# A change to a kernel

A Trainium2 kernel in raw Bass. Each change is traced through the code before it is run; then its result is given, and at the end why.

## The inputs

The reference program's inputs, by name, type and shape:

~~~text
x: float32 [4, 512, 512]
fside_BxSx1_0: float32 [4, 512, 1]
cond_2048: float32 [4, 512]
L1_cond_W_emb: float32 [512, 1024]
L1_cond_b_emb: float32 [1024]
L1_cond_g_norm: float32 [512]
L1_cond_W_qkv: float32 [512, 1536]
L1_cond_g_q: float32 [32]
L1_cond_g_k: float32 [32]
L1_cond_W_out: float32 [512, 512]
L2_cond_W_ih: float32 [512, 1536]
L2_cond_W_hh: float32 [512, 1536]
L2_cond_b_ih: float32 [1536]
L2_cond_b_hh: float32 [1536]
~~~

## The kernel

This version passes the check below. Parts that the changes do not touch are left out, as marked.

~~~python
from contextlib import ExitStack
import itertools
import concourse.bass as bass
from concourse import mybir
from concourse.alu_op_type import AluOpType as ALU
FP32 = mybir.dt.float32
FP16 = mybir.dt.float16
INT32 = mybir.dt.int32
INT16 = mybir.dt.int16
UINT16 = mybir.dt.uint16
ACT = mybir.ActivationFunctionType
AX = mybir.AxisListType
P = 128
B, S, D = 4, 512, 512
NT = S // P
NC = D // P
TOPK = 5120
HEADS = 16
DH = D // HEADS
# ... lines 20 to 24 left out
N_VALUES = S * D
PER = NT * D
HIGH_BITS, LOW_BITS = 15, 16
VECTORS = (("cond", 0, B * NC), ("fside", 16, B * NT), ("b_emb", 32, 2 * NC), ("g_norm", 40, NC),
           ("b_ih", 44, 3 * NC), ("b_hh", 56, 3 * NC))
VEC_ROWS = 68
FIRST_HIGH = B
FIRST_ABOVE = FIRST_HIGH + B * HIGH_BITS
FIRST_LOW = FIRST_ABOVE + B
# ... lines 34 to 39 stand in the diff
STARTS = [sum(LENGTHS[:q]) for q in range(len(LENGTHS))]
CHUNKS = len(LENGTHS)
CHUNK_AT = [(q, ss) for q, length in enumerate(LENGTHS) for ss in range(length)]
HALF_ROW = D // 2
ROW_GROUPS = 2
# ... lines 45 to 51 stand in the diff
row_power row_root row_rms diagonals x_turned normed_turned x_cols x_normed
projected qk_square qk_rows head_power values head_root qk_normed keys_gained
stack_high stack_low stack_turned heads_act heads_dve
scores top neg_top exp probs_turned probs_act probs_dve pv inv_weight inv_spread inv_turned inv_cols out_cols
w_out plus_o plus_w_out
# ... lines 57 to 62 left out
def count_kind(n):
    if n < FIRST_HIGH:
# ... lines 65 to 116 left out
class Kernel:
# ... lines 118 to 121 left out
        self.sem = {n: ctx.enter_context(nc.semaphore(n)) for n in SEMAPHORES}
        self.psum = ctx.enter_context(nc.psum_tensor("psum", [P, 8, 512], FP32))
        self.banks = [self.psum[:, i] for i in range(8)]
# ... lines 125 to 129 left out
    def view(self, region, at_kib, dtype, *shape):
        n = 1
        for s in shape:
            n *= s
        words = n * {FP32: 4, INT32: 4, FP16: 2, INT16: 2, UINT16: 2}[dtype] // 4
        flat = self.regions[region][:, int(at_kib * 256):int(at_kib * 256) + words]
        if dtype is not FP32:
            flat = flat.bitcast(dtype)
        names = " ".join(f"d{i}" for i in range(len(shape)))
        sizes = {f"d{i}": s for i, s in enumerate(shape[1:], 1)}
        return flat.rearrange(f"p ({names}) -> p {names}", **sizes) if len(shape) > 1 else flat
    def small(self, name, *shape, dtype=FP32):
        return self.ctx.enter_context(self.nc.sbuf_tensor(name, [P, *shape], dtype))
    def bank(self, i, *shape, at=0):
        n = 1
        for s in shape:
            n *= s
        names = " ".join(f"d{j}" for j in range(len(shape)))
        sizes = {f"d{j}": s for j, s in enumerate(shape[1:], 1)}
        flat = self.banks[i][:, at:at + n]
        return flat.rearrange(f"p ({names}) -> p {names}", **sizes) if len(shape) > 1 else flat
    def layout(self):
        view, small = self.view, self.small
        self.ident = small("ident", P)
        self.ident16 = small("ident16", P, dtype=FP16)
# ... lines 155 to 160 stand in the diff
        self.cond_rows = view("cond", 0, FP32, B, D)
        self.vec_rows = view("scratch", 0, FP32, P)[0:VEC_ROWS]
        self.vec = small("vec", VEC_ROWS)
        vec = {name: self.vec[:, at:at + n] for name, at, n in VECTORS}
        self.condT = vec["cond"].rearrange("p (b k) -> p b k", k=NC)
        self.fside = vec["fside"].rearrange("p (b t) -> p b t", t=NT)
        self.b_emb = vec["b_emb"]
        self.g_norm = vec["g_norm"]
        self.g_q = small("g_q", DH)
        self.g_k = small("g_k", DH)
        self.b_ih = vec["b_ih"].rearrange("p (g k) -> p g k", k=NC)
        self.b_hh = vec["b_hh"].rearrange("p (g k) -> p g k", k=NC)
        self.w_emb = view("cols", 0, FP32, NC, 2 * D)
        self.w_qkv = view("w_a", 0, FP32, NC, GATES * D)
        self.w_out = view("w_out", 0, FP32, NC, D)
        self.most = small("most", 2)
        self.absmax = small("absmax", 2)
# ... lines 178 to 182 left out
        self.hh = [small(f"hh_{x}", 1) for x in ("absmax", "power", "scale", "unscale")]
# ... lines 184 to 188 left out
        self.logit_scale = small("logit_scale", 1)
        self.minus_logit_scale = small("minus_logit_scale", 1)
# ... lines 191 to 196 stand in the diff
        self.v = view("work", 0, FP32, B, NT, D)
        self.flat = [self.v[:, b].rearrange("p t d -> p (t d)") for b in range(B)]
        self.neg_max, self.total = small("neg_max", B, NT), small("total", B, NT)
        self.row_scale = small("row_scale", B, NT)
        self.keys = view("w_b", 0, INT16, B, PER)
        self.lows = view("w_b", 0, UINT16, B, PER)
        self.halves = [f.bitcast(INT16).rearrange("p (n two) -> p n two", two=2) for f in self.flat]
        self.uhalves = [f.bitcast(UINT16).rearrange("p (n two) -> p n two", two=2) for f in self.flat]
        self.masks = [view("cols", 16 + 4 * b, FP16, PER // P, P) for b in range(B)]
# ... lines 206 to 216 left out
        self.pivot = small("pivot", B)
        self.neg_pivot = small("neg_pivot", B)
        self.eq = view("w_hh", 20, FP16, NT, D)
        self.prefix = view("w_hh", 12, FP32, NT, D)
        self.n_eq = small("n_eq", B, NT)
        self.n_gt = small("n_gt", B)
        self.gt_sign = small("gt_sign", B)
        self.side = [view(*place, FP16, NT, D) for place in (("scratch", 0), ("w_hh", 0), ("w_hh", 4), ("w_hh", 8))]
        self.earlier = small("earlier", B, NT)
        self.quota = small("quota", B, NT)
        self.row_eq = small("row_eq", B)
        self.squares = view("cols", 30, FP32, D)
        self.row_power = small("row_power", B, NT)
        self.row_rms = small("row_rms", B, NT)
        self.xT = view("cols", 0, FP32, NC, B, S)
        self.diagonal = view("work", 24, FP32, NT, P)
        self.qk = view("work", 0, FP32, NT, QK, DH)
        self.sq_qk = view("work", 24, FP32, QK, DH)
        self.stacks_of = [[view("work", 28, FP16, HEADS, 4, DH), view(*place, FP16, HEADS, 4, DH)]
                          for place in (("cond", 0), ("rows", 0), ("rows", 8), ("rows", 16))]
        self.probs = [view("rows", 8 * b, FP32, 4, S) for b in range(B)]
        self.probT = view("work", 0, FP32, HPG, NT, S)
        self.xnT = view("work", 16, FP32, NC, S)
        self.qT = view("scratch", 0, FP16, HEADS, S)
        self.kT = view("w_b", 0, FP16, HEADS, S)
        self.values = view("w_b", 16, FP32, NT, D)
        self.oT = view("cond", 0, FP32, NC, S)
# ... lines 244 to 249 left out
        self.place = view("cond", 0, FP32, B, D)
# ... lines 251 to 262 left out
        self.rows_out = view("w_b", 0, FP32, 4, D)
        self.both = small("both", GATES, NC)
    def slots(self, i):
        return self.bank(i, COPIES, 2, B, 4)
R_BANK, Z_BANK, N_BANK, SIDE_BANK = (0, 3), (1, 4), (2, 5), (6, 7)
# ... lines 268 to 276 stand in the diff
    e.dma_start(k.w_out, k.d_w_out.rearrange("(k p) n -> p k n", p=P)).then_inc(s["w_out_in"], 16)
    e.wait_ge(s["masked"], NT * B)
    for c in range(NC):
        e.dma_start(k.w_hh_raw[:, c], k.d_w_hh[c * P:(c + 1) * P]).then_inc(s["w_hh_in"], 16)
    e.wait_ge(s["projected"], 3 * NT * B)
    e.dma_start(k.w_ih, k.d_w_ih.rearrange("(k p) n -> p k n", p=P)).then_inc(s["w_ih_in"], 16)
    e.wait_ge(s["plus_w_out"], NC * B)
    e.wait_ge(s["w_out"], NC * B)
    e.wait_ge(s["scores"], 2 * len(UNITS) * B)
    e.wait_ge(s["pv"], 2 * NC * B)
    e.dma_start(k.place.rearrange("p b d -> p (b d)"),
                k.d_cond.rearrange("b d -> (b d)").partition_broadcast(P)).then_inc(s["grid_in"], 16)
# ... lines 289 to 299 left out
def pool_program(e, k):
    s = k.sem
    e.memset(k.ident[:], 0.0).then_inc(s["const"], 1)
    e.memset(k.ident16[:], 0.0).then_inc(s["const"], 1)
    e.memset(k.ones[:], 1.0).then_inc(s["const"], 1)
    e.memset(k.ones16[:], 1.0).then_inc(s["const"], 1)
    e.memset(k.zero[:], 0.0).then_inc(s["const"], 1)
    e.wait_ge(s["const"], 5)
    for m in (k.ident, k.ident16):
        e.affine_select(out=m[:], in_=m[:], compare_op=ALU.not_equal, fill=1.0, base=0, pattern=[[-1, P]],
                        channel_multiplier=1).then_inc(s["const"], 1)
# ... lines 311 to 324 stand in the diff
            e.partition_all_reduce(k.hh[0][:], k.hh_chunk_most[:, NC:], P, bass.bass_isa.ReduceOp.max).then_inc(s["absmax"], 1)
        for t in range(NT):
            pool_keys(e, k, b, t)
            if t == 0 and b + 1 < B:
                pool_mask(e, k, b + 1)
# ... lines 330 to 334 left out
        for g in range(NC):
# ... lines 336 to 340 left out
            if b:
                e.wait_ge(s["w_out"], NC * b)
# ... lines 343 to 348 left out
def pool_mask(e, k, b):
    s = k.sem
    for t in range(NT):
        e.wait_ge(s["taken"], 4 * b + t + 1)
        e.wait_ge(s["prefix"], 2 * (4 * b + t) + 1)
        e.tensor_tensor(k.x[:, b, t], k.x[:, b, t], k.eq[:, t], ALU.add).then_inc(s["masked"], 1)
# ... lines 355 to 383 left out
    for half in range(2):
# ... lines 385 to 388 left out
    for half in range(2):
# ... lines 390 to 392 left out
        for half in range(2):
# ... lines 394 to 413 left out
def act_program(e, k):
    s = k.sem
    rows = {"cond": k.d_cond.rearrange("b (k p) -> (b k) p", p=P), "fside": k.d_fside.rearrange("b (t p) o -> (b t) (p o)", p=P),
            "b_emb": k.d_b_emb.rearrange("(k p) -> k p", p=P), "g_norm": k.d_g_norm.rearrange("(k p) -> k p", p=P),
            "b_ih": k.d_b_ih.rearrange("(k p) -> k p", p=P), "b_hh": k.d_b_hh.rearrange("(k p) -> k p", p=P)}
    for name, at, n in VECTORS:
        e.dma_start(k.vec_rows[at:at + n], rows[name]).then_inc(s["side_in"], 16)
    e.dma_start(k.g_q[:], k.d_g_q.partition_broadcast(P)).then_inc(s["small_in"], 16)
    e.dma_start(k.g_k[:], k.d_g_k.partition_broadcast(P)).then_inc(s["small_in"], 16)
    e.wait_ge(s["vec"], 1)
    e.activation(k.vec[:], k.bank(7, VEC_ROWS), ACT.Copy).then_inc(s["vec"], 1)
    for b in range(B):
        e.wait_ge(s["row_max"], b + 1)
        for t in range(NT):
            e.activation(k.v[:, b, t], k.x[:, b, t], ACT.Exp, bias=k.neg_max[:, b, t:t + 1],
# ... lines 429 to 440 stand in the diff
    act_columns(e, k, 0)
    logit_scale = act_register(e, "act_logit_scale", k.logit_scale)
    for b in range(B):
        act_attention(e, k, b, logit_scale)
    act_gru(e, k)
    for i, b in enumerate((0, 2)):
# ... lines 447 to 456 stand in the diff
        b = n % B
        e.wait_ge(s["mask_summed"], n + 1)
        e.activation(k.counts[:, b:b + 1], k.bank(b, 2)[:, 0:1], ACT.Copy).then_inc(s["sum_copied"], 1)
# ... lines 460 to 462 left out
    act_bound(e, k, COUNTS - 1)
def act_way(e, k, n):
# ... lines 465 to 473 left out
    if kind == "above":
        e.activation(k.low_shift[:, col], count, ACT.Identity, bias=k.shift[:, col]).then_inc(s["signed"], 1)
# ... lines 476 to 502 left out
def act_row_roots(e, k, b):
    s = k.sem
    e.wait_ge(s["row_rms"], 2 * b + 1)
    e.activation(k.row_rms[:, b], k.row_rms[:, b], ACT.Sqrt).then_inc(s["row_root"], 1)
def act_columns(e, k, b):
    s = k.sem
    if b == 0:
        e.wait_ge(s["prepared"], 15)
    else:
        e.wait_ge(s["pv"], 2 * NC * b)
    for c in range(NC):
        e.wait_ge(s["normed_turned"], NC * b + c + 1)
        e.activation(k.xnT[:, c], k.bank(2 + c % 2, S), ACT.Identity, scale=k.col_scale[:, c, b:b + 1],
                     bias=k.col_shift[:, c, b:b + 1]).then_inc(s["x_normed"], 1)
def act_take_projected(e, k, b, t):
    s = k.sem
    n = NT * b + t
    if n:
# ... lines 521 to 527 stand in the diff
    e.activation(k.head_power[:, t], k.head_power[:, t], ACT.Sqrt).then_inc(s["head_root"], 1)
def act_stack(e, k, b, t, i):
# ... lines 530 to 532 left out
    src = k.qk[:, t, i * HEADS:(i + 1) * HEADS].unsqueeze(2).broadcast_to([P, HEADS, 2, DH])
# ... lines 534 to 537 left out
    e.activation(hi, src, ACT.Copy).then_inc(s["stack_high"], 1)
def act_turn_stack(e, k, b, t, i):
# ... lines 540 to 542 left out
    if t == i == 0:
        e.wait_ge(s["x_cols"], NC * (b + 1))
    e.activation((k.qT, k.kT)[i][:, 0:8, t * P:(t + 1) * P], to, ACT.Copy).then_inc(s["heads_act"], 1)
# ... lines 546 to 559 left out
def act_divide(e, k, b, g):
    s = k.sem
    e.wait_ge(s["inv_turned"], NC * b + g + 1)
    e.activation(k.oT[:, g], k.bank(7, S), ACT.Copy).then_inc(s["inv_cols"], 1)
def act_attention(e, k, b, logit_scale):
    s = k.sem
    act_take_projected(e, k, b, 0)
    for t in range(1, NT):
# ... lines 568 to 576 left out
        elif t == 1:
            act_row_powers(e, k, b + 1)
        elif t == 2:
            act_row_roots(e, k, b + 1)
# ... lines 581 to 586 stand in the diff
        act_exponentials(e, k, b, n, logit_scale)
    for n, (g, t, pair) in enumerate(UNITS):
        u = len(UNITS) * b + n
# ... lines 590 to 596 left out
        e.activation(k.probT[:, 2 * pair, :, t * P:(t + 1) * P], k.bank(4, NT, P), ACT.Copy).then_inc(s["probs_act"], 1)
        if n + AHEAD < len(UNITS):
# ... lines 599 to 606 left out
def act_put(e, k, st, half):
    s = k.sem
    h = "AB"[half]
    q, ss = CHUNK_AT[st]
# ... lines 611 to 626 left out
def act_take_rows(e, k, i, bank):
# ... lines 628 to 633 left out
    e.activation(k.rows_out[:, slot, part * HALF_ROW:(part + 1) * HALF_ROW], k.bank(bank, HALF_ROW), ACT.Copy).then_inc(s["rows_out"], 1)
def act_hat(e, k, i):
# ... lines 636 to 638 left out
    if second:
        e.wait_ge(s["hat"], 2 * n + 1)
        e.activation(k.sampling[:, b, c], k.away[:, n % 2], ACT.Relu, scale=-1.0, bias=k.ones[:, 0:1]).then_inc(s["hat"], 1)
    else:
        e.wait_ge(s["grid"], 2 * B + b + 1)
        if n > 1:
            e.wait_ge(s["hat"], 2 * n - 2)
# ... lines 646 to 651 stand in the diff
    scale = act_register(e, "act_scale", k.gate_scale)
    e.wait_ge(s["gru_first"], 3)
# ... lines 654 to 656 left out
    for half in range(2):
        act_put(e, k, 0, half)
    for st in range(S):
# ... lines 660 to 676 left out
def act_sigmoid_r(e, k, st, half, unscale):
# ... lines 678 to 680 left out
    e.activation(k.mix[half][:, :, :, 3], k.rz[half][:, 0], ACT.Sigmoid, scale=unscale).then_inc(s[f"rsig{h}"], 1)
def act_give(e, k, st, half, minus_unscale):
# ... lines 683 to 685 left out
    e.activation(k.give[half][:, :, :, 2], k.rz[half][:, 1], ACT.Sigmoid, scale=minus_unscale).then_inc(s[f"give{h}"], 1)
# ... lines 687 to 689 left out
    e.wait_ge(s[f"nline{h}"], st + 1)
    e.activation(k.line[half][:, :, :, 0], k.nline[half][:, :, :, 3], ACT.Tanh, scale=unscale).then_inc(s[f"tanh{h}"], 1)
# ... lines 692 to 698 stand in the diff
    dve_weights(e, k, 1)
    dve_row_max(e, k, 3)
# ... lines 701 to 704 left out
    dve_mask(e, k, 2)
    e.wait_ge(s["diagonal"], 4 * B)
# ... lines 707 to 719 stand in the diff
        dve_attention(e, k, b)
    dve_gru(e, k)
    for b in (1, 3):
        e.wait_ge(s["last_rows"], b + 1)
        e.wait_ge(s[f"out{b}"], 16 * (NT - 1))
        e.tensor_copy(k.rows_out[:, b], k.bank(b, D)).then_inc(s["last_taken_dve"], 1)
def dve_row_max(e, k, b):
    s = k.sem
    e.wait_ge(s[f"x_in{b}"], 16)
    e.tensor_reduce(k.neg_max[:, b], k.x[:, b], AX.X, ALU.max, negate=True).then_inc(s["row_max"], 1)
def dve_weights(e, k, b):
    s = k.sem
    e.wait_ge(s["exp_rows"], 4 * (b + 1))
    e.reciprocal(k.row_scale[:, b], k.total[:, b]).then_inc(s["weighted"], 1)
    e.wait_ge(s["weighted"], 6 * b + 1)
    e.scalar_tensor_tensor(k.row_scale[:, b], k.row_scale[:, b], float(S) ** -0.5, k.fside[:, b],
                           ALU.mult, ALU.mult).then_inc(s["weighted"], 1)
# ... lines 737 to 746 stand in the diff
    e.tensor_tensor(k.gain[:], k.g_q[:], k.g_k[:], ALU.mult).then_inc(done, 1)
    e.wait_ge(s["vec"], 2)
    e.tensor_reduce(k.most[:, 0:1], k.condT.rearrange("p b k -> p (b k)"), AX.X, ALU.max,
# ... lines 750 to 755 stand in the diff
    e.wait_ge(done, 5)
    e.tensor_scalar(k.power[:].bitcast(INT32), k.guarded[:].bitcast(INT32), 0x7F800000, None, ALU.bitwise_and).then_inc(done, 1)
    e.wait_ge(done, 6)
    e.reciprocal(k.inverse[:], k.power[:]).then_inc(done, 1)
    e.wait_ge(done, 7)
    e.tensor_scalar(k.h_unscale[:], k.power[:, 0:1], 2.0 ** -12, None, ALU.mult).then_inc(done, 1)
    e.tensor_scalar(k.h_scale[:], k.inverse[:, 0:1], 2.0 ** 12, None, ALU.mult).then_inc(done, 1)
    e.tensor_scalar(k.gain[:], k.gain[:], k.inverse[:, 1:2], None, ALU.mult).then_inc(done, 1)
    e.tensor_scalar(k.minus_logit_scale[:], k.power[:, 1:2], -float(DH) ** -0.5, None, ALU.mult).then_inc(done, 1)
    e.tensor_scalar(k.logit_scale[:], k.power[:, 1:2], float(DH) ** -0.5, None, ALU.mult).then_inc(done, 1)
    e.wait_ge(done, 12)
def dve_scales(e, k):
    s = k.sem
    done = s["prepared"]
    e.wait_ge(s["sums"], 1)
    e.tensor_tensor(k.emb[:], k.bank(7, 2 * NC, B), k.b_emb.unsqueeze(2).broadcast_to([P, 2 * NC, B]), ALU.add).then_inc(done, 1)
    e.wait_ge(done, 13)
    e.tensor_scalar(k.col_scale[:], k.emb[:, :NC], 1.0, None, ALU.add).then_inc(done, 1)
    e.wait_ge(done, 14)
    e.tensor_tensor(k.col_scale[:], k.col_scale[:], k.g_norm.unsqueeze(2).broadcast_to([P, NC, B]), ALU.mult).then_inc(done, 1)
# ... lines 776 to 788 left out
def dve_search(e, k):
    s = k.sem
    dve_rank(e, k)
    for n in range(FIRST_HIGH, COUNTS):
        dve_mask(e, k, n)
# ... lines 794 to 799 stand in the diff
    e.wait_ge(s["pivot"], 1)
    e.tensor_copy(uwhole[:, :, 0], k.low[:]).then_inc(s["pivot"], 1)
    e.wait_ge(s["pivot"], 3)
    e.tensor_scalar(k.neg_pivot[:], k.pivot[:], -1.0, None, ALU.mult).then_inc(s["pivot"], 1)
def dve_rank(e, k):
# ... lines 805 to 808 left out
    e.tensor_scalar(k.lack[:], clear, -1.0, float(TOPK - N_VALUES) - 0.5, ALU.mult, ALU.add).then_inc(s["ranked"], 1)
    e.tensor_scalar(k.over[:], clear, float(N_VALUES - 2 * TOPK + 1), None, ALU.add).then_inc(s["ranked"], 1)
    e.wait_ge(s["ranked"], 1)
    e.tensor_scalar(k.bound[:], k.enough[:], 2.0, -1.0, ALU.mult, ALU.add).then_inc(s["ranked"], 1)
# ... lines 813 to 815 left out
    e.tensor_tensor(k.shift[:], k.lack[:], k.over[:], ALU.add).then_inc(s["ranked"], 1)
def dve_mask(e, k, n):
# ... lines 818 to 828 left out
    elif kind == "above":
        e.wait_ge(s["bound"], bounds_before(n - B) + 1)
        e.tensor_scalar(k.above[:, col], k.bound[:, col], 0.5, 0.5, ALU.mult, ALU.add).then_inc(s["highs"], 1)
        e.tensor_scalar(k.high[:, col], k.bound[:, col], 0.5, -0.5, ALU.mult, ALU.add).then_inc(s["highs"], 1)
# ... lines 833 to 835 left out
        e.scalar_tensor_tensor(k.lows[:, b], k.keys[:, b], k.high[:, col], k.uhalves[b][:, :, 0],
                               ALU.is_equal, ALU.mult).then_inc(s["lows"], 1)
    elif i == 0:
# ... lines 839 to 847 left out
    e.scalar_tensor_tensor(k.w16[:, c, 0].rearrange("p a n -> p (a n)"), k.w_hh_raw[:, c], k.hh[2][:], k.w_kept[:, c],
                           ALU.mult, ALU.subtract).then_inc(s["w_low"], 1)
def dve_mask_equal(e, k, b):
    s = k.sem
    q = 7 * b + 1
    e.wait_ge(s["gt_sign"], b + 1)
    if b:
        e.wait_ge(s["masked"], NT * b)
    for t in range(NT):
        e.tensor_scalar(k.eq[:, t], k.side[b][:, t], 0.0, 0.0, ALU.is_equal, ALU.add,
                        accum_out=k.n_eq[:, b, t:t + 1]).then_inc(s["equal"], 1)
    e.wait_ge(s["equal"], 4 * (b + 1))
    for t in range(1, NT):
        e.wait_ge(s["quota"], q + t - 1)
        e.tensor_tensor(k.earlier[:, b, t:t + 1], k.earlier[:, b, t - 1:t], k.n_eq[:, b, t - 1:t], ALU.add).then_inc(s["quota"], 1)
    e.wait_ge(s["quota"], q + 3)
    e.tensor_tensor(k.row_eq[:, b:b + 1], k.earlier[:, b, NT - 1:NT], k.n_eq[:, b, NT - 1:NT], ALU.add).then_inc(s["quota"], 1)
    e.wait_ge(s["quota"], q + 4)
    e.tensor_scalar(k.n_gt[:, b:b + 1], k.gt_sign[:, b:b + 1], k.row_eq[:, b:b + 1], float(PER),
                    ALU.subtract, ALU.add).then_inc(s["quota"], 1)
# ... lines 868 to 873 stand in the diff
        e.scalar_tensor_tensor(k.x[:, b, t], k.side[b][:, t], 0.0, k.x[:, b, t], ALU.is_gt, ALU.add).then_inc(s["prefix"], 1)
        e.tensor_tensor_scan(k.prefix[:, t], k.eq[:, t], k.zero[:].broadcast_to([P, D]), 0.0, ALU.add, ALU.add).then_inc(s["prefix"], 1)
def dve_mask_quota(e, k, b):
    s = k.sem
    e.wait_ge(s["places"], b + 1)
    e.tensor_scalar(k.quota[:, b], k.bank(6, B, NT)[:, b], -1.0, float(TOPK), ALU.mult, ALU.add).then_inc(s["quota"], 1)
def dve_mask_taken(e, k, b):
    s = k.sem
    e.wait_ge(s["quota"], 7 * b + 8)
    e.wait_ge(s["prefix"], 8 * (b + 1))
    for t in range(NT):
        e.scalar_tensor_tensor(k.eq[:, t], k.prefix[:, t], k.quota[:, b, t:t + 1], k.eq[:, t],
                               ALU.is_le, ALU.mult).then_inc(s["taken"], 1)
def dve_row_scales(e, k, b):
    s = k.sem
    e.wait_ge(s["row_power"], NT * (b + 1))
# ... lines 890 to 895 stand in the diff
    if b:
# ... lines 897 to 905 stand in the diff
        e.tensor_copy(k.xT[:, c, b], k.bank(c % 2, S)).then_inc(s["x_cols"], 1)
def dve_take_projected(e, k, b, t):
    s = k.sem
    n = NT * b + t
    e.wait_ge(s["qk_square"], 2 * n + 2)
# ... lines 911 to 922 stand in the diff
    e.wait_ge(s["head_power"], 3 * n + 3)
    e.wait_ge(s["qk_rows"], 2 * n + 2)
    e.tensor_tensor(k.qk[:, t], k.qk[:, t], k.head_power[:, t].unsqueeze(2).broadcast_to([P, QK, DH]),
# ... lines 926 to 950 left out
def dve_maxima(e, k, b, n):
    s = k.sem
    pair = UNITS[n][2]
    cols = unit_columns(n)
    u = len(UNITS) * b + n
    if n == 0 and b:
        e.wait_ge(s["exp"], 2 * u)
    e.wait_ge(s["scores"], 2 * u + 2)
    e.tensor_reduce(k.top[:, cols], k.psum[:, 2 * pair:2 * pair + 2], AX.X, ALU.max).then_inc(s["top"], 1)
    if b == B - 1:
        e.wait_ge(s["top"], u + 1)
        e.tensor_tensor(k.neg_top[:, cols], k.top[:, cols], k.minus_logit_scale[:].broadcast_to([P, 2]), ALU.mult).then_inc(s["neg_top"], 1)
# ... lines 963 to 968 left out
def dve_scale_of(e, k, tiles, name, reduced):
    s = k.sem
    absmax, power, scale, unscale = tiles
# ... lines 972 to 980 left out
def dve_attention(e, k, b):
# ... lines 982 to 990 left out
    for t in range(1, NT):
# ... lines 992 to 1001 left out
        elif t == 2:
# ... lines 1003 to 1005 left out
    dve_stack(e, k, b, NT - 1, 0)
# ... lines 1007 to 1019 stand in the diff
            dve_maxima(e, k, b, n + AHEAD)
# ... lines 1021 to 1023 left out
        if n % 8 == 0 and n:
            e.wait_ge(s["pv"], 2 * (NC * b + g - 1) + 1)
# ... lines 1026 to 1031 stand in the diff
            if spread:
                e.wait_ge(s["inv_spread"], spread)
# ... lines 1034 to 1039 left out
def dve_place(e, k, i):
    s = k.sem
    r, b = divmod(i, B)
    place = k.place[:, b]
# ... lines 1044 to 1047 left out
    if r == 0:
        e.tensor_scalar(place, place, 1.0, 0.5, ALU.add, ALU.mult).then_inc(s["grid"], 1)
    elif r == 1:
        e.tensor_scalar(place, place, float(D - 1), float(D - 1), ALU.mult, ALU.min).then_inc(s["grid"], 1)
    else:
        e.tensor_scalar(place, place, 0.0, None, ALU.max).then_inc(s["grid"], 1)
def dve_add_states(e, k, tile, b, c):
    s = k.sem
    rows = slice(tile * P, (tile + 1) * P)
# ... lines 1057 to 1061 left out
def dve_gru(e, k):
    s = k.sem
    done = s["gru_first"]
# ... lines 1065 to 1073 left out
    for bank in R_BANK + Z_BANK:
        e.memset(k.slots(bank)[:, 0, :, :, 2], 0.0).then_inc(done, 1)
    for half in range(2):
# ... lines 1077 to 1081 left out
    for half in range(2):
        first = k.state[:, 0, 2 * half:2 * half + 2]
# ... lines 1084 to 1126 left out
def dve_high(e, k, st, half, nxt):
# ... lines 1128 to 1133 left out
    e.tensor_tensor_scan(k.parts[nxt][half][:].rearrange("p c b q -> p (c b q)"), k.give[half][:].rearrange("p c b q -> p (c b q)"),
                         k.line[half][:].rearrange("p c b q -> p (c b q)"), 0.0, ALU.mult, ALU.add).then_inc(s[f"high{h}"], 1)
def dve_line(e, k, st, half):
# ... lines 1137 to 1141 left out
    e.tensor_tensor_scan(line, k.give[half][:].rearrange("p c b q -> p (c b q)"), line, 0.0,
                         ALU.mult, ALU.add).then_inc(s[f"line{h}"], 1)
# ... lines 1144 to 1150 left out
def pe_program(e, k):
    s = k.sem
# ... lines 1153 to 1160 stand in the diff
        pe_attention(e, k, b)
    pe_gru(e, k)
    tile = NT - 1
    rows = slice(tile * P, (tile + 1) * P)
    for b in range(B):
        e.wait_ge(s["x3"], NC * (B * tile + b + 1))
        for c in range(NC):
            made = e.matmul(k.bank(b, D), k.xT[:, c, b, rows], k.sampling[:, b, c], start=(c == 0), stop=(c == NC - 1))
# ... lines 1169 to 1181 stand in the diff
    s = k.sem
    b = n % B
    if cs[0] == 0:
# ... lines 1185 to 1187 left out
    for c in cs:
        made = e.matmul(k.bank(b, 2), k.masks[b][:, c], k.ones16[:, 0:2], start=(c == 0), stop=(c == PER // P - 1))
    if cs[-1] == PER // P - 1:
        made.then_inc(s["mask_summed"], 1)
# ... lines 1192 to 1197 stand in the diff
    e.matmul(k.bank(4 + b, 4)[:, 2:3], k.ones16[:], k.counts[:, b:b + 1], start=True, stop=True).then_inc(s["counted"], 1)
def pe_search(e, k):
    for n in range(COUNTS):
        pe_count(e, k, n, range(PAIRS_AHEAD))
        if n and n != FIRST_HIGH:
            pe_sum(e, k, n - 1)
        pe_count(e, k, n, range(PAIRS_AHEAD, PER // P))
        if n == FIRST_HIGH - 1:
            pe_sum(e, k, n)
    pe_sum(e, k, COUNTS - 1)
def pe_places(e, k, b):
# ... lines 1209 to 1213 left out
    elif b > 1:
        e.wait_ge(s["out_cols"], NC * (b - 1))
    e.matmul(places[:, b], k.before[:], k.n_eq[:, b], start=True, stop=False)
    e.wait_ge(s["quota"], 7 * b + 7)
    e.matmul(places[:, b], k.ones[:], k.earlier[:, b], start=False, stop=True).then_inc(s["places"], 1)
def pe_columns(e, k, b):
    s = k.sem
# ... lines 1221 to 1241 stand in the diff
    for i in outputs:
        bank = 3 * (t % 2) + i
        if t == 0:
            e.wait_ge(s["x_normed"], NC * (b + 1))
            e.wait_ge(s["x_cols"], NC * (b + 1))
            if b == 0 and i == 0:
                e.wait_ge(s["w_qkv_in"], 16)
        elif t == 1:
            if b and i:
                e.wait_ge(s[("probs_act", "probs_dve")[i - 1]], len(UNITS) * b)
        elif i < 2:
            e.wait_ge(s["qk_rows"], 2 * (n - 2) + i + 1)
        else:
            e.wait_ge(s["values"], n - 1)
        for c in range(NC):
            made = e.matmul(k.bank(bank, D), k.xnT[:, c, t * P:(t + 1) * P], k.w_qkv[:, c, i * D:(i + 1) * D],
                            start=(c == 0), stop=(c == NC - 1))
        made.then_inc(s["projected"], 1)
def pe_turn_stack(e, k, b, t, i):
# ... lines 1261 to 1264 left out
    for half in range(2):
        to = k.banks[6 + half][:].bitcast(FP16).rearrange("p (h n) -> p h n", h=8)
        if t == i == half == 0 and b + 1 < B:
            e.wait_ge(s["quota"], 7 * (b + 1) + 8)
        if t or i:
            e.wait_ge(s[("heads_act", "heads_dve")[half]], n)
        elif b:
            e.wait_ge(s[("out_cols", "inv_cols")[half]], NC * b)
# ... lines 1273 to 1285 stand in the diff
            elif m == 2:
                e.wait_ge(s["values"], n + 3)
            else:
# ... lines 1289 to 1297 stand in the diff
    u = len(UNITS) * b + n
    if n == 0:
        e.wait_ge(s["heads_act"], TURNS * (b + 1))
        e.wait_ge(s["heads_dve"], TURNS * (b + 1))
    for i in range(2):
        h = g * HPG + 2 * pair + i
        if n >= 2:
            e.wait_ge(s["exp"], 2 * (u - 2) + i + 1)
        elif b:
            e.wait_ge(s["plus_w_out"], NC * (b - 1) + 2 * pair + i + 1)
        elif n == 0:
            e.wait_ge(s["qk_rows"], 2 * NT)
            e.wait_ge(s["values"], NT)
        e.matmul(k.bank(2 * pair + i, S), k.qT[:, h, t * P:(t + 1) * P], k.kT[:, h], start=True, stop=True).then_inc(s["scores"], 1)
def pe_turn(e, k, b, n):
# ... lines 1313 to 1315 left out
    for i in range(2):
        slot, bank = 2 * pair + i, 4 + i
# ... lines 1318 to 1323 left out
        for kt in range(NT):
            made = e.transpose(k.bank(bank, NT, P)[:, kt], k.probs[b][:, slot, kt * P:(kt + 1) * P], k.ident[:])
        made.then_inc(s["probs_turned"], 1)
def pe_weighted_values(e, k, b, g, half, kt):
# ... lines 1328 to 1338 left out
    for i in range(HPG):
        h = g * HPG + i
        made = e.matmul(k.banks[6][DH * i:DH * i + DH, queries], k.values[:, kt, h * DH:(h + 1) * DH], k.probT[:, i, kt, queries],
                        start=(kt == 0), stop=(kt == NT - 1), tile_position=(0, DH * i))
    if kt == NT - 1:
        made.then_inc(s["pv"], 1)
def pe_divide(e, k, b, g):
# ... lines 1346 to 1352 left out
    for t in range(NT):
        made = e.matmul(k.bank(7, S)[:, t * P:(t + 1) * P], k.oT[:, g, t * P:(t + 1) * P], k.ident[:], start=True, stop=True)
    made.then_inc(s["inv_turned"], 1)
def pe_attention(e, k, b):
    pe_project(e, k, b, 0, (0, 1, 2))
    if b + 1 < B:
        pe_places(e, k, b + 1)
    for t in range(1, NT):
# ... lines 1361 to 1379 stand in the diff
        pe_turn(e, k, b, n)
        if n >= 4:
# ... lines 1382 to 1393 left out
def pe_gate_products(e, k, q, j, products, number):
# ... lines 1395 to 1402 left out
    for c in products:
        made = e.matmul(k.bank(SIDE_BANK[number % 2], B * LENGTHS[q]), k.w_ih[:, c, block * P:(block + 1) * P],
# ... lines 1405 to 1416 left out
def pe_row_products(e, k, i, products, number):
# ... lines 1418 to 1425 left out
    for c in products:
        made = e.matmul(k.bank(SIDE_BANK[number % 2], HALF_ROW), k.xT[:, c, b, tile * P:(tile + 1) * P], k.sampling[:, b, c, cols],
# ... lines 1428 to 1430 left out
def pe_gru(e, k):
# ... lines 1432 to 1436 left out
    for st in range(S):
        now = st % 2
        started, ready = set(), set()
        for u in GRU_UNITS:
# ... lines 1441 to 1451 left out
            first = (h, g) not in started
# ... lines 1453 to 1460 left out
            for ch in range(2):
                for c in range(2):
                    for part in range(2):
                        made = e.matmul(k.slots(bank)[:, :, ch, :, 0:2], k.w16[:, 2 * read + c, part, NC * "rzn".index(g) + 2 * half + ch],
# ... lines 1465 to 1499 left out
~~~

## The check

Each version is built for the chip and then run in the instruction-level simulator with its race detector on. The run must end, and the outputs must be finite and agree with the reference within bounds. A version can fail by a data race, a semaphore race, a deadlock, NaN or inf, wrong values, a read of memory that it has not written, or a refusal by the build. The simulator fills memory that was never written with NaN and refuses most reads of bytes that still belong to an earlier tile.

## Change 1, to the kernel above

~~~diff
--- before.py
+++ after.py
@@ -34,6 +34,12 @@
 COUNTS = FIRST_LOW + B * LOW_BITS
 UNITS = [(g, t, pair) for g in range(NC) for t in range(NT) for pair in range(2)]
 AHEAD = 2
+def values_in_turn(b, t):
+    return b > 0 or t < 2
+def projected_count(b, t, i):
+    if values_in_turn(b, t):
+        return 3 * (NT * b + t) + i + 1
+    return (9 + t if i == 2 else 2 * (t + 1) + i + 1)
 TURNS = 2 * NT
 LONG = 64
 LENGTHS = [32, 32] + [LONG] * ((S - 64) // LONG)
@@ -45,7 +51,7 @@
 COPIES = 5
 SEMAPHORES = """
 x_in0 x_in1 x_in2 x_in3 side_in cond_in small_in w_hh_in w_emb_in w_qkv_in w_out_in w_ih_in grid_in out0 out1 out2 out3
-const vec row_max weighted exp_rows diagonal keys_act keys_dve
+const vec emb_products emb_rows row_max weighted exp_rows diagonal keys_act keys_dve
 prepared sums absmax hh_most hh_scale w_high w_low w_kept
 mask_made mask_summed sum_copied counted ranked signed bound highs lows
 pivot gt_sign equal quota places prefix taken masked
@@ -155,6 +161,7 @@
         self.ones = small("ones", P)
         self.ones16 = small("ones16", P, dtype=FP16)
         self.zero = small("zero", 1)
+        self.warm = small("warm", B + 2)
         self.before = small("before", P)
         self.feature = small("feature", NC)
         self.x = view("rows", 0, FP32, B, NT, D)
@@ -191,6 +198,7 @@
         self.w_hh_raw = view("w_hh", 0, FP32, NC, GATES * D)
         self.w16 = view("w_hh", 0, FP16, NC, 2, GATES * NC, P)
         self.w_kept = view("rows", 0, FP16, NC, GATES * D)
+        self.emb_rows = view("scratch", 4, FP32, 2 * D)[0:B]
         self.emb = small("emb", 2 * NC, B)
         self.col_scale = small("col_scale", NC, B)
         self.col_shift = self.emb[:, NC:]
@@ -268,9 +276,10 @@
 def sp_program(e, k):
     s = k.sem
     e.dma_start(k.x[:, 0], k.d_x[0].rearrange("(t p) d -> p t d", p=P)).then_inc(s["x_in0"], 16)
-    e.dma_start(k.cond_rows.rearrange("p b d -> p (b d)"),
-                k.d_cond.rearrange("b d -> (b d)").partition_broadcast(P)).then_inc(s["cond_in"], 16)
     for b in range(1, B):
+        if b == 2:
+            e.dma_start(k.cond_rows.rearrange("p b d -> p (b d)"),
+                        k.d_cond.rearrange("b d -> (b d)").partition_broadcast(P)).then_inc(s["cond_in"], 16)
         e.dma_start(k.x[:, b], k.d_x[b].rearrange("(t p) d -> p t d", p=P)).then_inc(s[f"x_in{b}"], 16)
     e.dma_start(k.w_emb, k.d_w_emb.rearrange("(k p) n -> p k n", p=P)).then_inc(s["w_emb_in"], 16)
     e.dma_start(k.w_qkv, k.d_w_qkv.rearrange("(k p) n -> p k n", p=P)).then_inc(s["w_qkv_in"], 16)
@@ -311,14 +320,13 @@
     e.affine_select(out=k.before[:], in_=k.ones[:], compare_op=ALU.is_gt, fill=0.0, base=0, pattern=[[1, P]],
                     channel_multiplier=-1).then_inc(s["const"], 1)
     e.iota(k.feature[:], [[P, NC]], base=0, channel_multiplier=1, allow_small_or_imprecise_dtypes=True).then_inc(s["const"], 1)
-    e.wait_ge(s["prepared"], 3)
-    e.partition_all_reduce(k.absmax[:], k.most[:], P, bass.bass_isa.ReduceOp.max).then_inc(s["absmax"], 1)
     for b in range(B):
         for t in range(NT):
             e.wait_ge(s["weighted"], 6 * b + 3 + t)
             e.affine_select(out=k.v[:, b, t, t * P:(t + 1) * P], in_=k.v[:, b, t, t * P:(t + 1) * P], compare_op=ALU.not_equal,
                             fill=LOWEST, base=0, pattern=[[-1, P]], channel_multiplier=1).then_inc(s["diagonal"], 1)
-    pool_mask(e, k, 0)
+    e.wait_ge(s["prepared"], 3)
+    e.partition_all_reduce(k.absmax[:], k.most[:], P, bass.bass_isa.ReduceOp.max).then_inc(s["absmax"], 1)
     for b in range(B):
         if b == B - 1:
             e.wait_ge(s["hh_most"], NC + 1)
@@ -429,12 +437,14 @@
                          accum_out=k.total[:, b, t:t + 1]).then_inc(s["exp_rows"], 1)
         if b:
             act_keys(e, k, b - 1, NT)
+    act_embed(e, k)
     act_keys(e, k, B - 1, NT // 2)
     act_search(e, k)
     e.wait_ge(s["pivot"], 4)
     for b in range(B):
         e.activation(k.side[b].rearrange("p t d -> p (t d)"), k.flat[b], ACT.Sign,
                      bias=k.neg_pivot[:, b:b + 1], accum_out=k.gt_sign[:, b:b + 1]).then_inc(s["gt_sign"], 1)
+    act_table(e, k, B, ACT.Sqrt)
     e.wait_ge(s["gt_sign"], B)
     act_row_powers(e, k, 0)
     act_row_roots(e, k, 0)
@@ -447,10 +457,17 @@
         e.wait_ge(s["last_rows"], b + 1)
         e.wait_ge(s[f"out{b}"], 16 * (NT - 1))
         e.activation(k.rows_out[:, b], k.bank(b, D), ACT.Copy).then_inc(s["last_taken_act"], 1)
+def act_table(e, k, i, function):
+    e.activation(k.warm[:, i:i + 1], k.ones[:, 0:1], function)
 def act_keys(e, k, b, tiles):
     s = k.sem
     e.wait_ge(s["diagonal"], 4 * b + tiles)
     e.activation(k.keys[:, b, :tiles * D], k.halves[b][:, :tiles * D, 1], ACT.Copy).then_inc(s["keys_act"], 1)
+def act_embed(e, k):
+    s = k.sem
+    for half in range(2):
+        e.wait_ge(s["emb_products"], half + 1)
+        e.activation(k.emb_rows[:, half * D:(half + 1) * D], k.banks[4 + half][0:B, :], ACT.Copy).then_inc(s["emb_rows"], 1)
 def act_search(e, k):
     s = k.sem
     for n in range(COUNTS):
@@ -521,7 +538,7 @@
         e.wait_ge(s["head_power"], 3 * n - 2)
     for i in range(2):
         bank = 3 * (t % 2) + i
-        e.wait_ge(s["projected"], 3 * n + i + 1)
+        e.wait_ge(s["projected"], projected_count(b, t, i))
         e.activation(k.sq_qk[:, i * HEADS:(i + 1) * HEADS], k.bank(bank, HEADS, DH), ACT.Square).then_inc(s["qk_square"], 1)
         e.activation(k.qk[:, t, i * HEADS:(i + 1) * HEADS], k.bank(bank, HEADS, DH), ACT.Copy).then_inc(s["qk_rows"], 1)
     e.wait_ge(s["head_power"], 3 * n + 2)
@@ -581,6 +598,7 @@
     act_turn_stack(e, k, b, NT - 2, 1)
     act_stack(e, k, b, NT - 1, 0)
     act_stack(e, k, b, NT - 1, 1)
+    act_table(e, k, b, ACT.Exp)
     act_turn_stack(e, k, b, NT - 1, 0)
     act_turn_stack(e, k, b, NT - 1, 1)
     for n in range(AHEAD):
@@ -646,6 +664,7 @@
         e.activation(k.away[:, n % 2], k.place[:, b], ACT.Abs, scale=-1.0, bias=k.feature[:, c:c + 1]).then_inc(s["hat"], 1)
 def act_gru(e, k):
     s = k.sem
+    act_table(e, k, B + 1, ACT.Sigmoid)
     e.wait_ge(s["hh_scale"], 8)
     unscale = act_register(e, "act_unscale", k.gate_unscale)
     minus_unscale = act_register(e, "act_minus_unscale", k.minus_gate_unscale)
@@ -692,7 +711,6 @@
 def dve_program(e, k):
     s = k.sem
     dve_row_max(e, k, 0)
-    dve_prepare(e, k)
     dve_row_max(e, k, 1)
     dve_weights(e, k, 0)
     dve_row_max(e, k, 2)
@@ -707,13 +725,10 @@
     e.tensor_copy(k.keys[:, B - 1, PER // 2:], k.halves[B - 1][:, PER // 2:, 1]).then_inc(s["keys_dve"], 1)
     e.wait_ge(s["keys_dve"], 1)
     dve_mask(e, k, 3)
+    dve_prepare_most(e, k)
     dve_search(e, k)
     e.memset(k.earlier[:, :, 0:1], 0.0).then_inc(s["quota"], 1)
-    dve_mask_equal(e, k, 0)
-    dve_mask_prefix(e, k, 0)
-    dve_mask_quota(e, k, 0)
-    dve_mask_taken(e, k, 0)
-    dve_scales(e, k)
+    dve_first_mask(e, k)
     dve_row_scales(e, k, 0)
     dve_columns(e, k, 0)
     for b in range(B):
@@ -737,10 +752,11 @@
     e.wait_ge(s["weighted"], 6 * b + 2)
     if b == 0:
         e.wait_ge(s["cond_in"], 16)
+        e.wait_ge(s["vec"], 2)
     for t in range(NT):
         e.scalar_tensor_tensor(k.v[:, b, t], k.v[:, b, t], k.row_scale[:, b, t:t + 1], k.cond_rows[:, b],
                                ALU.mult, ALU.mult).then_inc(s["weighted"], 1)
-def dve_prepare(e, k):
+def dve_prepare_most(e, k):
     s = k.sem
     done = s["prepared"]
     e.wait_ge(s["small_in"], 32)
@@ -750,6 +766,9 @@
                     apply_absolute_value=True).then_inc(done, 1)
     e.wait_ge(done, 1)
     e.tensor_reduce(k.most[:, 1:2], k.gain[:], AX.X, ALU.max, apply_absolute_value=True).then_inc(done, 1)
+def dve_prepare(e, k):
+    s = k.sem
+    done = s["prepared"]
     e.wait_ge(s["absmax"], 1)
     e.tensor_scalar(k.guarded[:, 0:1], k.absmax[:, 0:1], 1.0, None, ALU.max).then_inc(done, 1)
     e.tensor_scalar(k.guarded[:, 1:2], k.absmax[:, 1:2], 2.0 ** -60, None, ALU.max).then_inc(done, 1)
@@ -794,6 +813,7 @@
     bounds = B * (HIGH_BITS + LOW_BITS)
     whole = k.pivot[:].bitcast(INT16).rearrange("p (n two) -> p n two", two=2)
     uwhole = k.pivot[:].bitcast(UINT16).rearrange("p (n two) -> p n two", two=2)
+    dve_prepare(e, k)
     e.wait_ge(s["bound"], bounds)
     e.tensor_scalar(k.low[:], k.bound[:], 0.5, -0.5, ALU.mult, ALU.add).then_inc(s["pivot"], 1)
     e.tensor_copy(whole[:, :, 1], k.high[:]).then_inc(s["pivot"], 1)
@@ -868,6 +888,22 @@
     e.wait_ge(s["quota"], q + 5)
     e.scalar_tensor_tensor(k.earlier[:, b], k.n_gt[:, b:b + 1].broadcast_to([P, NT]), 0.5, k.earlier[:, b],
                            ALU.mult, ALU.add).then_inc(s["quota"], 1)
+def dve_first_mask(e, k):
+    s = k.sem
+    dve_mask_equal(e, k, 0)
+    for t in range(NT):
+        e.tensor_tensor_scan(k.prefix[:, t], k.eq[:, t], k.zero[:].broadcast_to([P, D]), 0.0, ALU.add, ALU.add).then_inc(s["prefix"], 1)
+    dve_scales(e, k)
+    dve_mask_quota(e, k, 0)
+    for t in range(NT):
+        e.wait_ge(s["quota"], 8)
+        e.wait_ge(s["prefix"], t + 1)
+        e.scalar_tensor_tensor(k.eq[:, t], k.prefix[:, t], k.quota[:, 0, t:t + 1], k.eq[:, t],
+                               ALU.is_le, ALU.mult).then_inc(s["taken"], 1)
+        e.scalar_tensor_tensor(k.x[:, 0, t], k.side[0][:, t], 0.0, k.x[:, 0, t], ALU.is_gt, ALU.add).then_inc(s["prefix"], 1)
+        e.wait_ge(s["taken"], t + 1)
+        e.wait_ge(s["prefix"], NT + t + 1)
+        e.tensor_tensor(k.x[:, 0, t], k.x[:, 0, t], k.eq[:, t], ALU.add).then_inc(s["masked"], 1)
 def dve_mask_prefix(e, k, b):
     s = k.sem
     for t in range(NT):
@@ -890,6 +926,10 @@
     e.tensor_scalar(k.row_rms[:, b], k.row_power[:, b], 1.0 / D, EPS, ALU.mult, ALU.add).then_inc(s["row_rms"], 1)
     e.wait_ge(s["row_root"], b + 1)
     e.reciprocal(k.row_rms[:, b], k.row_rms[:, b]).then_inc(s["row_rms"], 1)
+def dve_diagonals(e, k, b):
+    s = k.sem
+    for t in range(NT):
+        e.tensor_scalar(k.diagonal[:, t], k.ident[:], k.row_rms[:, b, t:t + 1], None, ALU.mult).then_inc(s["diagonals"], 1)
 def dve_columns(e, k, b):
     s = k.sem
     e.wait_ge(s["row_rms"], 2 * b + 2)
@@ -897,9 +937,8 @@
         e.wait_ge(s["pv"], 2 * NC * b)
     else:
         e.wait_ge(s["gt_sign"], B)
-    for t in range(NT):
-        e.tensor_scalar(k.diagonal[:, t], k.ident[:], k.row_rms[:, b, t:t + 1], None, ALU.mult).then_inc(s["diagonals"], 1)
     if b == 0:
+        dve_diagonals(e, k, b)
         e.wait_ge(s["row_power"], NT)
     for c in range(NC):
         e.wait_ge(s["x_turned"], NC * b + c + 1)
@@ -911,12 +950,16 @@
     if n:
         e.wait_ge(s["qk_normed"], n)
     e.tensor_reduce(k.head_power[:, t], k.sq_qk, AX.X, ALU.add).then_inc(s["head_power"], 1)
-    e.wait_ge(s["projected"], 3 * n + 3)
-    e.tensor_copy(k.values[:, t], k.bank(3 * (t % 2) + 2, D)).then_inc(s["values"], 1)
+    if values_in_turn(b, t):
+        dve_values(e, k, b, t)
     e.wait_ge(s["head_power"], 3 * n + 1)
     e.tensor_scalar(k.head_power[:, t], k.head_power[:, t], 1.0 / DH, EPS, ALU.mult, ALU.add).then_inc(s["head_power"], 1)
     e.wait_ge(s["head_root"], n + 1)
     e.reciprocal(k.head_power[:, t], k.head_power[:, t]).then_inc(s["head_power"], 1)
+def dve_values(e, k, b, t):
+    s = k.sem
+    e.wait_ge(s["projected"], projected_count(b, t, 2))
+    e.tensor_copy(k.values[:, t], k.bank(3 * (t % 2) + 2, D)).then_inc(s["values"], 1)
 def dve_norm_heads(e, k, b, t):
     s = k.sem
     n = NT * b + t
@@ -1007,13 +1050,17 @@
     dve_stack(e, k, b, NT - 1, 1)
     if b:
         dve_out_adds(e, k, b - 1, (0, 1))
+    else:
+        dve_values(e, k, b, NT - 2)
+        dve_values(e, k, b, NT - 1)
     dve_turn_stack(e, k, b, NT - 1, 0)
     dve_turn_stack(e, k, b, NT - 1, 1)
     if b:
         dve_out_adds(e, k, b - 1, (2,))
+    dve_maxima(e, k, b, 0)
+    if b:
         dve_out_adds(e, k, b - 1, (3,))
-    for n in range(AHEAD):
-        dve_maxima(e, k, b, n)
+    dve_maxima(e, k, b, 1)
     for n, (g, t, pair) in enumerate(UNITS):
         u = len(UNITS) * b + n
         if n + AHEAD < len(UNITS):
@@ -1026,6 +1073,8 @@
         if n % 8 == 4 and n > 4:
             e.wait_ge(s["pv"], 2 * (NC * b + g))
         e.tensor_copy(k.probT[:, 2 * pair + 1, :, t * P:(t + 1) * P], k.bank(5, NT, P)).then_inc(s["probs_dve"], 1)
+        if n == 2 and b + 1 < B:
+            dve_diagonals(e, k, b + 1)
         if n % 8 == 7:
             e.wait_ge(s["exp"], 2 * u + 2)
             spread = NC * b + g
@@ -1153,8 +1202,9 @@
     e.wait_ge(s["const"], 9)
     e.wait_ge(s["side_in"], 16 * len(VECTORS))
     e.transpose(k.bank(7, VEC_ROWS), k.vec_rows, k.ident[0:VEC_ROWS, 0:VEC_ROWS]).then_inc(s["vec"], 1)
+    pe_embed(e, k)
     pe_search(e, k)
-    pe_embed(e, k)
+    pe_embed_columns(e, k)
     pe_places(e, k, 0)
     pe_columns(e, k, 0)
     for b in range(B):
@@ -1169,13 +1219,19 @@
         made.then_inc(s["last_rows"], 1)
 def pe_embed(e, k):
     s = k.sem
-    e.wait_ge(s["signed"], COUNTS - FIRST_HIGH)
     e.wait_ge(s["w_emb_in"], 16)
     e.wait_ge(s["vec"], 2)
+    for half in range(2):
+        for c in range(NC):
+            made = e.matmul(k.banks[4 + half][0:B, :], k.condT[:, :, c], k.w_emb[:, c, half * D:(half + 1) * D],
+                            start=(c == 0), stop=(c == NC - 1))
+        made.then_inc(s["emb_products"], 1)
+def pe_embed_columns(e, k):
+    s = k.sem
+    e.wait_ge(s["signed"], COUNTS - FIRST_HIGH)
     ss = k.bank(7, 2 * NC, B)
     for j in range(2 * NC):
-        for c in range(NC):
-            made = e.matmul(ss[:, j], k.w_emb[:, c, j * P:(j + 1) * P], k.condT[:, :, c], start=(c == 0), stop=(c == NC - 1))
+        made = e.transpose(ss[:, j], k.emb_rows[:, j * P:(j + 1) * P], k.ident[0:B, 0:B])
     made.then_inc(s["sums"], 1)
 PAIRS_AHEAD = 10
 def pe_count(e, k, n, cs):
@@ -1192,6 +1248,8 @@
 def pe_sum(e, k, n):
     s = k.sem
     b = n % B
+    if n == 0:
+        e.wait_ge(s["emb_rows"], 2)
     e.wait_ge(s["sum_copied"], n + 1)
     if n == FIRST_HIGH - 1:
         e.wait_ge(s["vec"], 2)
@@ -1221,21 +1279,23 @@
     e.wait_ge(s["masked"], NT * (b + 1))
     if b == 0:
         e.wait_ge(s["bound"], B * (HIGH_BITS + LOW_BITS))
-    for c in range(NC):
-        raw, nrm = k.bank(c % 2, S), k.bank(2 + c % 2, S)
-        if c >= 2:
-            e.wait_ge(s["x_cols"], NC * b + c - 1)
-        elif b:
-            e.wait_ge(s["exp"], 2 * len(UNITS) * b)
-        for t in range(NT):
-            made = e.transpose(raw[:, t * P:(t + 1) * P], k.x[:, b, t, c * P:(c + 1) * P], k.ident[:])
-        made.then_inc(s["x_turned"], 1)
-        e.wait_ge(s["diagonals"], NT * (b + 1))
-        if c >= 2:
-            e.wait_ge(s["x_normed"], NC * b + c - 1)
-        for t in range(NT):
-            made = e.matmul(nrm[:, t * P:(t + 1) * P], k.x[:, b, t, c * P:(c + 1) * P], k.diagonal[:, t], start=True, stop=True)
-        made.then_inc(s["normed_turned"], 1)
+    for first in range(0, NC, 2):
+        for c in (first, first + 1):
+            if c >= 2:
+                e.wait_ge(s["x_cols"], NC * b + c - 1)
+            elif b:
+                e.wait_ge(s["exp"], 2 * len(UNITS) * b)
+            for t in range(NT):
+                made = e.transpose(k.bank(c % 2, S)[:, t * P:(t + 1) * P], k.x[:, b, t, c * P:(c + 1) * P], k.ident[:])
+            made.then_inc(s["x_turned"], 1)
+        for c in (first, first + 1):
+            e.wait_ge(s["diagonals"], NT * (b + 1))
+            if c >= 2:
+                e.wait_ge(s["x_normed"], NC * b + c - 1)
+            for t in range(NT):
+                made = e.matmul(k.bank(2 + c % 2, S)[:, t * P:(t + 1) * P], k.x[:, b, t, c * P:(c + 1) * P], k.diagonal[:, t],
+                                start=True, stop=True)
+            made.then_inc(s["normed_turned"], 1)
 def pe_project(e, k, b, t, outputs):
     s = k.sem
     n = NT * b + t
@@ -1273,13 +1333,15 @@
         for h in range(8):
             made = e.transpose(to[:, h], stack[:, half * 8 + h].rearrange("p a d -> p (a d)"), k.ident16[:])
         made.then_inc(s["stack_turned"], 1)
-def pe_out_matmuls(e, k, b, ms):
+def pe_out_matmuls(e, k, b, ms, cs=range(NC)):
     s = k.sem
     e.wait_ge(s["out_cols"], NC * (b + 1))
     if b == 0:
         e.wait_ge(s["w_out_in"], 16)
     for m in ms:
-        if b < B - 1:
+        if cs[0]:
+            pass
+        elif b < B - 1:
             n = NT * (b + 1)
             if m < 2:
                 e.wait_ge(s["qk_rows"], 2 * (n + 2) + m + 1)
@@ -1289,9 +1351,10 @@
                 e.wait_ge(s["qk_rows"], 2 * (n + 3) + 1)
         elif m == 0:
             e.wait_ge(s["exp"], 2 * len(UNITS) * B)
-        for c in range(NC):
+        for c in cs:
             made = e.matmul(k.bank(m, S), k.w_out[:, c, m * P:(m + 1) * P], k.oT[:, c], start=(c == 0), stop=(c == NC - 1))
-        made.then_inc(s["w_out"], 1)
+        if cs[-1] == NC - 1:
+            made.then_inc(s["w_out"], 1)
 def pe_scores(e, k, b, n):
     s = k.sem
     g, t, pair = UNITS[n]
@@ -1361,19 +1424,25 @@
         pe_project(e, k, b, t, (0,))
         if t > 1:
             pe_turn_stack(e, k, b, t - 2, 1)
-        pe_project(e, k, b, t, (1, 2))
+        pe_project(e, k, b, t, (1, 2) if values_in_turn(b, t) else (1,))
         pe_turn_stack(e, k, b, t - 1, 0)
     if b:
         pe_out_matmuls(e, k, b - 1, (0,))
+    else:
+        pe_project(e, k, b, NT - 2, (2,))
     pe_turn_stack(e, k, b, NT - 2, 1)
     if b:
         pe_out_matmuls(e, k, b - 1, (1, 2))
+    else:
+        pe_project(e, k, b, NT - 1, (2,))
     pe_turn_stack(e, k, b, NT - 1, 0)
     pe_turn_stack(e, k, b, NT - 1, 1)
     if b:
-        pe_out_matmuls(e, k, b - 1, (3,))
-    for n in range(AHEAD):
-        pe_scores(e, k, b, n)
+        pe_out_matmuls(e, k, b - 1, (3,), range(0, 2))
+    pe_scores(e, k, b, 0)
+    if b:
+        pe_out_matmuls(e, k, b - 1, (3,), range(2, NC))
+    pe_scores(e, k, b, 1)
     for n, (g, t, pair) in enumerate(UNITS):
         if n + AHEAD < len(UNITS):
             pe_scores(e, k, b, n + AHEAD)
~~~

### Trace

1. The diff, in order.
 - Helpers `values_in_turn` and `projected_count`; semaphores `emb_products`, `emb_rows`.
 - Tiles `warm` [P,6] and `emb_rows` (scratch 4 to 8 KiB, partitions 0 to 3).
 - SP: `cond_rows` load moved behind x[1].
 - Pool: `partition_all_reduce` moved later, `pool_mask(0)` removed.
 - ACT: `act_embed`, `act_table`, new `projected` wait values.
 - DVE: prepare split in two; `vec` wait in `dve_weights`; `dve_first_mask`; `dve_diagonals` split off and called at n == 2; values split off; maxima interleaved with out adds.
 - PE: embedding on banks 4 and 5, then transposes into bank 7; `pe_columns` in pairs; projections reordered for b = 0; `pe_out_matmuls` split.

2. `projected`, b = 0. PE issues t0: 1,2,3; t1: 4,5,6; t2: 7,8; t3: 9,10; then values t2: 11, t3: 12. `projected_count(0,2,i)` = 6+i+1 = 7,8. For t=3: 9,10. For i=2: 9+t = 11,12. For b=1, t=0: 13,14,15. All agree, and the total of 12 per batch keeps SP's `3 * NT * B`.

3. Does the delayed values projection reuse a bank too early? t=2 uses bank 2 and waits `values` 1; t=3 uses bank 5 and waits `values` 2. `dve_values` gives 3 and 4, and the first scores wait `values` NT. DVE waits for 11 and 12 before its last turns. PE issues those products ahead of `pe_turn_stack(NT - 1, ...)`, and they need only `values` 1 and 2. No cycle appears in the printed lines.

4. Embedding. lhsT `condT[:, :, c]` is [128,4], rhs is [128,512], the output is [4,512] fp32: one bank each, 4 and 5. Each half has one start and one stop. ACT copies both halves, then `pe_sum(0)` waits `emb_rows` 2 before bank 4 is rewritten, and bank 5 follows on PE. `pe_embed` waits `vec` 2 and the weights. ACT signalled `vec` before its exponentials, so `act_embed` makes no cycle. The transposes read [4,128] with `ident[0:B, 0:B]` and write [128,4], as `dve_scales` expects. `side[0]` occupies scratch 0 to 4 KiB, so it misses `emb_rows`. `qT` covers scratch 0 to 16 KiB but is written only after later PE turns. Other tenants in left-out layout lines cannot be judged.

5. `prepared`: the first part gives 1 to 3, Pool reduces after 3, `dve_prepare` gives 4 to 12, and scales give 13 to 15. Pool's diagonals need only `weighted`, which DVE finishes before `dve_prepare_most`. Closed.

6. Is `fside` read before `vec` is known written? In `dve_weights(0)` the read precedes `e.wait_ge(s["vec"], 2)`. However, `e.wait_ge(s["exp_rows"], 4 * (b + 1))` comes first, and those activations follow the `vec` activation on ACT, which the Trainium skill describes as strict FIFO, with engine increments firing at completion. That wait covers it.

7. First mask. `quota` runs 1 (memset), 2 to 4, 5, 6, 7, then 8 from `dve_mask_quota`. `pe_places(0)` needs 7. `prefix` runs 1 to 4 for scans and 5 to 8 for x. At t=0 the waits are 8, 1, then `taken` 1 and `prefix` 5; at t=3 they are `prefix` 4, then `taken` 4 and `prefix` 8. `masked` reaches 4. Pool's first `masked` increment waits `taken` 5 and `prefix` 9, both after DVE's four, so the two incrementing engines are ordered. `dve_scales` waits `sums`, issued on PE before `pe_places`. Closed.

8. `pe_columns` pairs: transposes 0 and 1 fill banks 0 and 1, products fill 2 and 3. c=2 waits `x_cols` 4b+1, c=3 waits 4b+2; the products wait `x_normed` likewise. DVE and ACT can drain each. Closed. `warm` indices reach 5 of 6, and `ones` is ordered through `vec` 1, which PE gives after `const` 9.

9. `dve_diagonals(e, k, b + 1)` at n == 2. Where does `diagonal` lie, and is that memory free then? `self.diagonal = view("work", 24, FP32, NT, P)` is 4*128*4 = 2048 bytes: work 24 to 26 KiB. `self.probT = view("work", 0, FP32, HPG, NT, S)`: the definition of HPG is left out. 16 heads over 4 groups, with `h = g * HPG + 2 * pair + i`, give 4. So `probT` takes 4*4*512*4 = 32768 bytes, work 0 to 32 KiB. Slot 3 starts at 24 KiB, and `probT[:, 3, 0, 0:512]` is exactly `diagonal`. The diff moves neither view.

10. By hand, b = 0. n=1 is (g0, t0, pair1): DVE writes `probT[:, 3, :, 0:128]`. n=2 is (0,1,0): DVE writes slot 1, then four diagonals over `probT[:, 3, 0, 0:512]`; columns 0:128 now hold `diagonal[:, 0]` instead of probabilities. n=3 writes slot 3 columns 128:256, erasing `diagonal[:, 1]`; n=5 erases the third and n=7 the fourth. Group 0's weighted values multiply `k.probT[:, i, kt, queries]` with i=3, kt=0, and the queries of tile t=0 take the diagonal matrix. n=9, which is (1,0,1), erases `diagonal[:, 0]`.

11. Could a wait save it? The old code made diagonals after `e.wait_ge(s["pv"], 2 * NC * b)` in `dve_columns(b)`, when `probT` was dead. That wait still stands but now guards no diagonal write for b > 0. `diagonals` reaches 8 during attention 0, so `pe_columns(1)` passes and reads whatever the last slot 3 copies left: probabilities of group 3. Normalised columns of batch 1 are then wrong, and likewise for batches 2 and 3.

12. Is it a race instead? PE must have slot 3 of the needed probabilities before weighted values, hence a `probs_dve` count from n=3 or later, and DVE gave that after the diagonals. In the old order `pe_columns(b+1)` could pass only after all `pv`, so PE had issued the weighted values first, which need the last copies. PE's reads therefore look ordered behind both writers. The n=3 copy after the diagonals is one DVE stream writing twice; no explicit wait on `diagonals` separates them. The Trainium skill gives VectorE a strict FIFO but warns that a same-engine read after a write needs a semaphore; this is write after write, so a race report is possible but not shown. Both writers leave finite numbers, so NaN is not indicated.

13. The split out matmuls keep bank 3 from c=0 to c=3, while `pe_scores(0)` uses banks 0 and 1; score unit 1 takes banks 2 and 3 and waits `plus_w_out` up to 4b. DVE adds part 3 between maxima 0 and 1, and maximum 0 needs scores 0, not scores 1. No cycle.

14. Weighing: the certain fault on every schedule is the reuse of work 24 to 26 KiB while `probT` is live. It corrupts head 3 of group 0 in batch 0 and then the normalisation of later batches. A report of unordered DVE writes is the lesser possibility. The forecast is finite but wrong values.

Verdict before the run: it gives wrong values (chance of passing: 4 in 100).

### Result

The version failed with a data race.

~~~text
RaceCondition: Single-core race (core 0)
WRITE(region_work) without proper synchronization with prior op WRITE(region_work) which is DVE instruction #315, but this WRITE is only synchronized with DVE instructions through #313.
Prior Instruction I-61173 : DVE TensorScalarPtr out=[dt.float32@region_work_set+6272:[[8256, 128], [1, 128]]] in=[dt.float32@ident_set:[[128, 128], [1, 128]], dt.float32@row_rms_set+5:[[16, 128], [1, 1]]] op0=AluOpType.mult reverse0=False op1=AluOpType.bypass reverse1=False apply_transpose=False is_tensor_scalar_addr=False is_scalar_tensor_tensor=False is_tensor_tensor_scan=False negate_second_output=False  update:S[diagonals]++1
Current Instruction I-61179 : DVE TensorCopy wait:S[probs_turned]>=8 out=[dt.float32@region_work_set+6272:[[8256, 128], [512, 4], [1, 128]]] in=[dt.float32@psum_set+2560:[[4096, 128], [1, 512]]]  update:S[probs_dve]++1
~~~

## Trying a fix

Steps 9 to 12 found this. Prior DVE #315 writes `diagonal[:, 1]` at work +6272 (6144 + 128); the current `TensorCopy` from bank 5 is the n=3 copy to `probT` slot 3, synchronized only through #313. Restoring the write after `dve_columns` waits for `pv` needs no extra memory.

~~~diff
--- before.py
+++ after.py
@@ -938,6 +938,6 @@
     else:
         e.wait_ge(s["gt_sign"], B)
+    dve_diagonals(e, k, b)
     if b == 0:
-        dve_diagonals(e, k, b)
         e.wait_ge(s["row_power"], NT)
     for c in range(NC):
@@ -1074,6 +1074,4 @@
             e.wait_ge(s["pv"], 2 * (NC * b + g))
         e.tensor_copy(k.probT[:, 2 * pair + 1, :, t * P:(t + 1) * P], k.bank(5, NT, P)).then_inc(s["probs_dve"], 1)
-        if n == 2 and b + 1 < B:
-            dve_diagonals(e, k, b + 1)
         if n % 8 == 7:
             e.wait_ge(s["exp"], 2 * u + 2)
~~~

Every batch now writes `diagonal` after the `pv` wait, when `probT` is dead. `diagonals` still gains NT per batch. The paired `pe_columns` issues two transposes first, and DVE needs neither of them to write the diagonals, so no cycle arises. No space is added. The remaining risk is a later fault hidden by this one, chiefly in the split out matmuls of batches 1 to 3 or in left-out lines. Chance of passing: 87 in 100.

The patched version passed the check.

The run confirms that the write restored behind the `pv` wait clears the race and leaves outputs within bounds; the patched version was not run on a chip. The patch cures the fault, since `diagonal` no longer meets live `probT`. It gives up the early diagonals beside attention; the other parts of the change stay. The forecast's "Every batch now writes `diagonal` after the `pv` wait" is false: batch 0 waits for `gt_sign`. Placing `diagonal` elsewhere would also keep it off `probT`, but only if those bytes are free during attention; the printed lines do not settle that.

## Why change 1 failed

The rule that decides the case comes from the message: two VectorE writes to the same bytes also need a wait or an explicit drain that covers the first. Before the change, `dve_columns` waited for `pv` before it wrote diagonals for b > 0, when `probT` was dead.

A chip would be harmed (not run): even with both writes in program order, the diagonals overwrite live probabilities and later copies destroy the diagonals before `pe_columns` reads them. The code settles that; the Trainium skill warns of read after write on one engine.

The trace in hindsight. Steps 9 to 11 reached the shared bytes and the damage correctly. Step 12 went wrong in ranking. It named the reported kind of pair, "one DVE stream writing twice; no explicit wait on `diagonals` separates them", then called a report "possible but not shown", resting on VectorE's FIFO order. Step 14 and the verdict repeated that ranking. The check counts two unordered writes to the same memory even when both are VectorE's, and the kernel's own style shows DVE waiting on its own increments, as in `e.wait_ge(s["head_power"], 3 * n + 1)`. Asking which completed DVE increment lies behind the n = 3 wait would have shown none after the diagonals. The race is also met while the program runs, in batch 0, so it comes ahead of any comparison of outputs.

Step 12's detour through PE's reads did not bear on the DVE pair. The patched version showed no further fault.

To carry over. When a write is moved earlier into a buffer that shares bytes with another, first check that the last use of the other's data comes before it. Then list the next reads and writes of those bytes, on the same engine and on others, and find the wait that covers the moved write. A wait put only between the two writes here would quiet the report and leave the overwritten values. Under this detector the queue order of two VectorE writes alone does not cover the first, and the race is reported before values are compared.
